# A change to a kernel

A Trainium2 kernel in Tile for eight cores. Each change is traced through the code before it is run; then its result is given, and at the end why.

## The inputs

From the reference program:

~~~python
kernel_name = 'mk_xattn_ffn_d1_seqx_r8_01d8c2'
~~~

The reference program's inputs, by name, type and shape, before any split over the cores:

~~~text
x: bfloat16 [1, 1024, 128]
ctx_1024: bfloat16 [1, 6404, 128]
L0_xattn_Wk: bfloat16 [128, 128]
L0_xattn_Wv: bfloat16 [128, 128]
L0_xattn_bv: bfloat16 [128]
L0_xattn_Wq: bfloat16 [128, 128]
L0_xattn_bq: bfloat16 [128]
L0_xattn_Wo: bfloat16 [128, 128]
L0_xattn_bo: bfloat16 [128]
L0_ffn_wqkv: bfloat16 [2, 128, 1536]
L0_ffn_q_scale: bfloat16 [2, 64]
L0_ffn_k_scale: bfloat16 [2, 64]
L0_ffn_wo: bfloat16 [2, 512, 128]
L0_ffn_ln_g: bfloat16 [2, 128]
L0_ffn_ln_b: bfloat16 [2, 128]
L0_ffn_w1: bfloat16 [2, 128, 682]
L0_ffn_b1: bfloat16 [2, 682]
L0_ffn_w2: bfloat16 [2, 341, 128]
L0_ffn_b2: bfloat16 [2, 128]
~~~

## The kernel

This version passes the check below. Parts that the changes do not touch are left out, as marked.

~~~python
import numpy as np
import ml_dtypes
from concourse import mybir, bass
from concourse.bass_isa import ReduceOp
BF = mybir.dt.bfloat16
F32 = mybir.dt.float32
A = mybir.AluOpType
AX = mybir.AxisListType.X
ET = mybir.EngineType
AF = mybir.ActivationFunctionType
G = [list(range(8))]
ASET = "natural_log_exp_and_others"
NEG = -1e30
NK = 6400
# ... lines 15 to 20 left out
class Cols:
    def __init__(self):
        self.parts, self.at, self.n = [], {}, 0
    def add(self, name, arr):
        a = np.zeros((128, arr.shape[1]), np.float32)
        a[: arr.shape[0]] = arr
        self.at[name] = (self.n, arr.shape[1])
# ... lines 28 to 31 left out
def rope(t0, n):
# ... lines 33 to 36 left out
    base = (half + 0.4 * 64) / (1.4 * 64)
    base = np.concatenate([base, base])[:, None]
    s = base ** (t[None, :] / 32.0)
    sg = np.concatenate([-np.ones(32), np.ones(32)])[:, None]
# ... lines 41 to 47 left out
def tables():
    c1 = Cols()
    c1.add("ident", np.eye(128))
    c2 = Cols()
    c2.add("cmat", np.eye(128) - 1.0 / 128)
    c2.add("jmat", np.full((128, 128), 1.0 / 128))
    k, q = np.arange(127)[:, None], np.arange(127)[None, :]
    c2.add("maskb", np.where((q >= k) & (q - k <= 64), 0.0, NEG))
    ind = np.zeros((128, 8, 16))
    sel = np.zeros((16, 8, 128))
    for s in range(2):
        for c in range(4):
            for p in range(2):
                ind[p * 64 : p * 64 + 64, 4 * s + c, 8 * s + 2 * c + p] = 1.0
                sel[8 * s + 2 * c + p, 4 * s + c, p * 64 : p * 64 + 64] = 1.0
    c2.add("ind", ind.reshape(128, 128))
    b = rope(1, 127)
    aq, ak = rope(-1, 2), rope(-65, 66)
    c2.add("rb", np.concatenate([b[0], b[2], b[1], b[3]], axis=1))
    c2.add("ra", np.concatenate([aq[0], ak[2], aq[1], ak[3]], axis=1))
    per = np.zeros((8, 128, 67), np.float32)
    kt, qt = np.arange(-65, 1)[:, None], np.arange(-1, 65)[None, :]
    ok = (qt >= kt) & (qt - kt <= 64)
# ... lines 71 to 77 stand in the diff
def kernel(tc, ins, outs):
    nc = tc.nc
    x, ctx, out = ins["x"], ins["ctx_1024"], outs[0]
    pe, dve, act, pool, sp = nc.tensor, nc.vector, nc.scalar, nc.gpsimd, nc.sync
    c1, c2, per, sel = tables()
    t1 = nc.inline_tensor(c1.array(), name="tab_one")
    t2 = nc.inline_tensor(c2.array(), name="tab_two")
    t4 = nc.inline_tensor(sel, name="tab_sel")
    t3 = nc.inline_tensor(per, name="tab_core")
    pid = sp.partition_id()
    pid_p = pool.partition_id()
    with tc.sbuf_pool(name="sb", bufs=1) as sb, tc.sbuf_pool(name="wk", bufs=2) as wk:
        cur = [sb]
        def T(shape, name, dt=BF):
            return cur[-1].tile(shape, dt, name=name)
        def mm(out, lhsT, rhs, start, stop=True):
            return pe.matmul(out, lhsT, rhs, start=start, stop=stop, skip_group_check=True)
        xo = T([128, 128], "xo")
        cx = T([128, 25, 260], "cx")
        cx4 = T([4, 130], "cx4")
        wqk = T([128, 2, 128], "wqk")
# ... lines 99 to 101 left out
        k3 = T([128, 67], "k3")
        k4 = T([16, 1024], "k4")
        bq = T([128, 1], "bq")
# ... lines 105 to 107 left out
        b2r = T([1, 2, 128], "b2r")
        wqkv = T([128, 2, 1536], "wqkv")
        wo = T([128, 2, 4, 128], "wo")
        w1 = T([128, 2, 684], "w1")
        w2 = T([114, 2, 3, 128], "w2")
        zero = T([128, 512], "zero")
        dve.memset(zero[:], 0.0)
# ... lines 115 to 117 left out
        dve.memset(w1[:, :, 682:684], 0.0)
        dve.memset(b1r[:, :, 682:684], 0.0)
        dve.memset(w2[96:114, :, 2], 0.0)
        cxv = ctx[0, 0:NK].rearrange("(p b s) d -> p b (s d)", p=128, s=2)
        def ctx_in(b0, b1):
# ... lines 123 to 131 stand in the diff
        for i, n in enumerate(["L0_xattn_bv", "L0_xattn_bo"]):
            pool.dma_start(out=vec[i : i + 1], in_=ins[n][:].unsqueeze(0))
        pool.dma_start(out=vec[2:4], in_=ins["L0_ffn_ln_g"][:, :])
        pool.dma_start(out=vec[4:6], in_=ins["L0_ffn_ln_b"][:, :])
        pool.dma_start(out=qk2[:, 0], in_=ins["L0_ffn_q_scale"][:, :])
        pool.dma_start(out=qk2[:, 1], in_=ins["L0_ffn_k_scale"][:, :])
        pool.dma_start(out=cx4[:, 0:128], in_=ctx[0, NK : NK + 4])
        sp.dma_start(out=wvo[:, 0], in_=ins["L0_xattn_Wv"][:, :])
        sp.dma_start(out=wvo[:, 1], in_=ins["L0_xattn_Wo"][:, :])
        ctx_in(10, 17)
        ctx_in(17, 25)
        sp.dma_start(out=k2[:], in_=t2[:])
        sp.dma_start(out=k3[:], in_=t3[bass.ds(pid, 1)].rearrange("o p c -> (o p) c"))
        sp.dma_start(out=k4[:], in_=t4[:])
        pool.dma_start(out=b1r[:, :, 0:682], in_=ins["L0_ffn_b1"][:, :].unsqueeze(0))
        pool.dma_start(out=b2r[:], in_=ins["L0_ffn_b2"][:, :].unsqueeze(0))
        for l in range(2):
            sp.dma_start(out=wqkv[:, l], in_=ins["L0_ffn_wqkv"][l])
            sp.dma_start(out=wo[:, l], in_=ins["L0_ffn_wo"][l].rearrange("(c p) d -> p c d", p=128))
            sp.dma_start(out=w1[:, l, 0:682], in_=ins["L0_ffn_w1"][l])
            sp.dma_start(out=w2[:, l, 0:2], in_=ins["L0_ffn_w2"][l, 0:228].rearrange("(c p) d -> p c d", p=114))
            sp.dma_start(out=w2[0:113, l, 2], in_=ins["L0_ffn_w2"][l, 228:341])
        def C(name, rows=128):
            t, cc = (k1, c1) if name in c1.at else (k2, c2)
            o, n = cc.at[name]
            return t[0:rows, o : o + n]
        ident, cmat, jmat = (C(n) for n in ("ident", "cmat", "jmat"))
        ones = T([128, 128], "ones")
        dve.memset(ones[:], 1.0)
        eps5 = T([128, 1], "eps5", F32)
        dve.memset(eps5[:], 1e-5)
# ... lines 163 to 166 left out
        mv = T([128, 2], "mv", F32)
        cxT = T([128, NK + 4], "cxT")
        qT = T([128, 128], "qT")
        xT32 = T([128, 128], "xT32", F32)
        xTb = T([128, 128], "xTb")
        mvo = T([128, 128], "mvo")
        mvoc = T([128, 128], "mvoc")
        cols = T([128, 8], "cols", F32)
        colb = T([128, 8], "colb")
        qsc = T([128, 8], "qsc", F32)
        tabB = T([128, 2, 508], "tabB")
        tabA = T([128, 2, 136], "tabA")
        mkB = T([127, 2, 127], "mkB")
        mkA = T([66, 2, 66], "mkA")
        wrot = T([128, 2, 16, 64], "wrot")
        woC = T([128, 2, 2, 4, 128], "woC")
# ... lines 183 to 186 left out
        prev = (pid_p + 7) % 8
        early = T([1, 1], "early")
        pool.tensor_copy(out=early[:], in_=ones[0:1, bass.ds(prev, 1)])
        def cross(ps, tag, safe, steps=()):
            steps = list(steps)
# ... lines 192 to 205 stand in the diff
                    a = 4 * g + i
                    mm(S[:, i], cxT[:, a * 128 : a * 128 + 128], qT[:], i == 0)
                return S
            def expo(S, g):
                P = wk.tile([128, 4, 128], BF, name="P", bufs=4)
                n = size(g)
                act.activation(out=P[:, 0:n], in_=S[:, 0:n], func=AF.Exp)
# ... lines 213 to 218 left out
            def score4():
                S4 = big()
                mm(S4[0:4, 0], cxT[:, NK : NK + 4], qT[:], True)
                return S4
            def value4(P4):
                mm(pu[:, 1:130], P4[:], cx4[:, 0:129], False, False)
            P4 = wk.tile([4, 128], BF, name="P4", bufs=1)
# ... lines 226 to 232 stand in the diff
                Ps[1] = expo(score(1), 1)
                flip(3)
                for g in range(13):
                    if g < 11:
                        Ps[g + 2] = expo(score(g + 2), g + 2)
                    if g < 9:
                        flip(g + 4)
                    if g == 8:
                        pt = ps.tile([128, 4, 128], BF, name="tr", bufs=2)
                        pe.transpose(pt[:, 0, 0:4], cx4[:, 0:128], ident[0:4, 0:4])
                        dve.tensor_copy(out=cxT[:, NK : NK + 4], in_=pt[:, 0, 0:4])
                    if g == 9:
                        S4 = score4()
                        act.activation(out=P4[:], in_=S4[0:4, 0], func=AF.Exp)
# ... lines 247 to 255 stand in the diff
            else:
                sf = T([128, 52, 128], "sf", F32)
                mx = T([128, 128], "mx", F32)
                ma = T([128, 128], "ma", F32)
                S4 = score4()
# ... lines 261 to 263 left out
                for g in range(13):
                    S = score(g)
                    for i in range(size(g)):
                        dve.tensor_copy(out=sf[:, 4 * g + i], in_=S[:, i])
                        dve.tensor_tensor(out=mx[:], in0=mx[:], in1=sf[:, 4 * g + i], op=A.max)
                pool.partition_all_reduce(ma[:], mx[:], 128, ReduceOp.max)
                dve.tensor_tensor(out=sf[0:4, 50], in0=sf[0:4, 50], in1=ma[0:4], op=A.subtract)
                act.activation(out=P4[:], in_=sf[0:4, 50], func=AF.Exp)
                value4(P4)
                for g in range(13):
                    P = wk.tile([128, 4, 128], BF, name="P", bufs=4)
                    for i in range(size(g)):
                        a = 4 * g + i
                        dve.tensor_tensor(out=sf[:, a], in0=sf[:, a], in1=ma[:], op=A.subtract)
                        act.activation(out=P[:, i], in_=sf[:, a], func=AF.Exp)
                    value(P, g)
            dve.tensor_reduce(out=dn[:], in_=pu[:, 0:130:129], axis=AX, op=A.add)
# ... lines 281 to 283 left out
            dve.tensor_scalar(out=un[:], in0=pu[:, 1:129], scalar1=rd[:], scalar2=None, op0=A.mult)
            put = ps.tile([128, 4, 128], BF, name="tr", bufs=2)
            pe.transpose(put[:, 0], un[:], ident)
            u = T([128, 128], f"uf{tag}")
            dve.tensor_copy(out=u[:], in_=put[:, 0])
            if not safe:
# ... lines 290 to 292 left out
        with tc.psum_pool(name="ps1", bufs=1) as ps:
            sm = lambda shape, dt=F32: ps.tile(shape, dt, name="misc", bufs=1)
            pdum = ps.tile([128, 512], F32, name="U")
            def warm(n):
                for _ in range(n):
                    mm(pdum[:, 0:128], zero[:, 0:128], zero[:, 0:128], True)
# ... lines 299 to 302 left out
            rs = T([128, 1], "rs", F32)
            xn = T([128, 128], "xn")
            xnT = T([128, 128], "xnT")
            def queries():
                dve.bn_stats(out=st[:], in_=xo[:])
                dve.bn_aggr(out=mv[:], in_=st[:])
                act.activation(out=rs[:], in_=mv[:, 1:2], func=AF.Ln, bias=eps5[:])
# ... lines 310 to 317 stand in the diff
                dve.tensor_copy(out=xnT[:], in_=px[:])
                pq = sm([128, 128])
                mm(pq[:], mk[:], xnT[:], True)
                dve.tensor_scalar(out=qT[:], in0=pq[:], scalar1=bk[:], scalar2=None, op0=A.add)
            steps = []
# ... lines 323 to 333 left out
            flag32 = T([128, 1], "flag32", F32)
            @steps.append
            def _():
                v = sm([128, 134], BF)
                pe.transpose(v[:, 0:6], vec[:], ident[0:6, 0:6])
                pe.transpose(v[:, 6:134], wvo[:, 1], ident)
                def then():
                    dve.tensor_copy(out=cols[:, 0:6], in_=v[:, 0:6])
                    dve.tensor_copy(out=woT[:], in_=v[:, 6:134])
                    dve.tensor_copy(out=colb[:, 0:6], in_=cols[:, 0:6])
                return then
            @steps.append
            def _():
                def then():
                    dve.tensor_reduce(out=woTs[:], in_=woT[:], axis=AX, op=A.add)
                    dve.tensor_scalar(out=woTs[:], in0=woTs[:], scalar1=1.0 / 128, scalar2=None, op0=A.mult)
                    dve.tensor_scalar(out=woTc[:], in0=woT[:], scalar1=woTs[:], scalar2=None, op0=A.subtract)
                return then
            @steps.append
            def _():
# ... lines 354 to 361 left out
            def _():
# ... lines 363 to 372 left out
            def _():
# ... lines 374 to 380 left out
            def _():
# ... lines 382 to 391 left out
            def _():
# ... lines 393 to 401 left out
            def _():
# ... lines 403 to 409 left out
            def tabs(eng, l, i):
                s = qsc[:, 2 * i + l : 2 * i + l + 1]
                eng.tensor_scalar(out=tabB[:, l, i * 127 : i * 127 + 127], in0=C("rb")[:, i * 127 : i * 127 + 127], scalar1=s, scalar2=None, op0=A.mult)
                o = [0, 2, 68, 70][i]
                n = [2, 66, 2, 66][i]
                eng.tensor_scalar(out=tabA[:, l, o : o + n], in0=C("ra")[:, o : o + n], scalar1=s, scalar2=None, op0=A.mult)
            def masks(eng, l):
                eng.tensor_scalar(out=mkB[:, l], in0=C("maskb", 127), scalar1=shf[0:127, l : l + 1], scalar2=None, op0=A.add)
                eng.tensor_scalar(out=mkA[:, l], in0=k3[0:66, 0:66], scalar1=shf[0:66, l : l + 1], scalar2=None, op0=A.add)
            @steps.append
            def _():
                return lambda: (tabs(dve, 0, 1), masks(dve, 0))
            @steps.append
            def _():
                return lambda: (tabs(dve, 0, 2), tabs(dve, 0, 3))
            def rotated(l):
                src = wqkv[:, l, 0:1024].rearrange("p (h f d) -> p h f d", h=16, f=2)
                dst = wrot[:, l].rearrange("p h (f d) -> p h f d", f=2)
                for hf in range(2):
                    pool.tensor_copy(out=dst[:, :, hf], in_=src[:, :, 1 - hf])
            def wocentre(l):
                wv = wo[:, l].rearrange("p c (f d) -> p c f d", f=2)
                acc = T([128, 4, 2, 32], f"wacc{l}", F32)
                wsum = acc[:, :, :, 0]
                h = 32
                while h:
                    a, b = (wv[:, :, :, 0:32], wv[:, :, :, 32:64]) if h == 32 else (acc[:, :, :, 0:h], acc[:, :, :, h : 2 * h])
                    pool.tensor_tensor(out=acc[:, :, :, 0:h], in0=a, in1=b, op=A.add)
                    h //= 2
                wsn = T([128, 4, 2], f"wsn{l}", F32)
                pool.tensor_scalar(out=wsn[:], in0=wsum, scalar1=-1.0 / 128, scalar2=None, op0=A.mult)
                for f in range(2):
                    bc = wsn[:, :, f].unsqueeze(2).to_broadcast([128, 4, 64])
                    pool.tensor_tensor(out=woC[:, l, f, :, f * 64 : f * 64 + 64], in0=wo[:, l, :, f * 64 : f * 64 + 64], in1=bc, op=A.add)
# ... lines 444 to 501 stand in the diff
                    nb = T([16, n], name)
                    act.activation(out=nb[:], in_=nf[:, 0:n], func=AF.Exp, scale=-0.5, bias=rnb[0:16])
                    return nb
# ... lines 505 to 625 stand in the diff
                    for i in range(3):
# ... lines 627 to 667 stand in the diff
                        gy = T([128, 1], "gy", F32)
# ... lines 669 to 681 stand in the diff
                        mm(pf[:, a], ones[0:1, 0:64], b2r[0:1, 1], False, False)
# ... lines 683 to 689 stand in the diff
                inc = cc.remote_dma_broadcast_einops(ev[:], fin[:], remote_sem=r, repeat="R p f -> S p R f")
                cc.wait_inc(r, inc, acquire=[ev[:]])
            sp.dma_start(out=out[0].rearrange("(r p a) d -> p r (a d)", p=64, a=2), in_=ev[:, :, 0:256])
            return ev
        def submax(S):
            ar = lambda o, i: pool.partition_all_reduce(o, i, 128, ReduceOp.max)
            res = []
            for name, n, c0, w in (("B", 127, 0, 127), ("A", 66, 254, 66)):
                s = wk.tile([128, 2, 2 * w], F32, name=f"s{name}", bufs=1)
                m = wk.tile([128, 2, 2 * w], F32, name=f"m{name}", bufs=1)
                dve.memset(s[:], NEG)
                dve.tensor_copy(out=s[0:n], in_=S[0:n, :, c0 : c0 + 2 * w])
                ar(m[:].rearrange("p e c -> p (e c)"), s[:].rearrange("p e c -> p (e c)"))
                res.append((s, m, n, w))
            (sB, mB, nB, wB), (sA, mA, nA, wA) = res
            ov = lambda t, w, a: t[:].rearrange("p e (c q) -> p e c q", q=w)[:, :, :, a : a + 64]
            for e in range(2):
                dve.tensor_tensor(out=ov(mB, 127, 0)[:, e], in0=ov(mB, 127, 0)[:, e], in1=ov(mA, 66, 2)[:, e], op=A.max)
                dve.tensor_copy(out=ov(mA, 66, 2)[:, e], in_=ov(mB, 127, 0)[:, e])
            for s, m, n, w in res:
# ... lines 710 to 716 stand in the diff
            dve.tensor_scalar(out=bad[:], in0=cnt[:], scalar1=FLAG_AT, scalar2=None, op0=A.is_lt)
        reg = nc.values_load(bad[0:1, 0:1], min_val=0, max_val=1)
        with tc.If(reg > 0):
            us = T([128, 128], "us")
            with tc.psum_pool(name="ps3", bufs=1) as ps, tc.sbuf_pool(name="sb3", bufs=1) as sb3:
                cur.append(sb3)
                dve.tensor_copy(out=us[:], in_=cross(ps, "s", True)[:])
            with tc.psum_pool(name="ps4", bufs=1) as ps, tc.sbuf_pool(name="sb4", bufs=1) as sb4:
                cur[-1] = sb4
                layers(ps, us, "s", True)
~~~

## The check

Each version is built for the chip and then run in the instruction-level simulator with its race detector on. The run must end, and the outputs must be finite and agree with the reference within bounds. A version can fail by a data race, a semaphore race, a deadlock, NaN or inf, wrong values, a read of memory that it has not written, or a refusal by the build. The simulator fills memory that was never written with NaN and refuses most reads of bytes that still belong to an earlier tile. Tile gives a tile its slot at its first write; tiles of one tag take their slots in the order in which the code first writes them, while other ready work may be reordered; a deadlock over slots is found when the kernel is built. The race detector takes semaphore waits and drains, with what follows from them, as order. Queue order serves between TensorE's matmuls and transposes, except in the row-tile case below; on another engine it does not order a compute instruction's write after an earlier compute instruction's read, whatever the distance. It also counts as data races, when nothing orders them, two engines on one PSUM bank and 32-partition quadrant, reads included; two matmuls from different row tiles of one tiling mode into one bank and quadrant; and two Pool instructions in which different Q7 cores both read or both write the same 16 partitions, the cores being counted from each operand's start partition. A wait on an engine's compute instruction covers its earlier compute instructions. Most reads of SBUF or PSUM bytes last written under another tensor's name are refused, padding included.

## Change 1, to the kernel above

~~~diff
--- before.py
+++ after.py
@@ -71,7 +71,7 @@
     for r in range(8):
         m = ok & ~((kt < 0) & (qt >= 0)) if r == 0 else ok
         per[r, :66, :66] = np.where(m, 0.0, NEG)
-        per[r, :, 66] = 0.0 if r == 0 else 1.0
+        per[r, :, 66] = 0.0 if r == 7 else 1.0
     return c1, c2, per.astype(ml_dtypes.bfloat16), sel.reshape(16, 1024).astype(ml_dtypes.bfloat16)
 def input_shard_spec():
     return {"x": (None, ("core_a", "core_b", "hbm"), None)}
@@ -123,9 +123,9 @@
             sp.dma_start(out=cx[:, b0:b1, 2:258], in_=cxv[:, b0:b1])
         sp.dma_start(out=xo[:], in_=x[0])
         act.dma_start(out=k1[:], in_=t1[:])
-        sp.dma_start(out=wqk[:, 0], in_=ins["L0_xattn_Wq"][:, :])
         sp.dma_start(out=wqk[:, 1], in_=ins["L0_xattn_Wk"][:, :])
-        act.dma_start(out=bq[:], in_=ins["L0_xattn_bq"][:].unsqueeze(1))
+        act.dma_start(out=wqk[:, 0], in_=ins["L0_xattn_Wq"][:, :])
+        pool.dma_start(out=bq[:], in_=ins["L0_xattn_bq"][:].unsqueeze(1))
         act.preload_act_table_set(ASET)
         ctx_in(0, 4)
         ctx_in(4, 10)
@@ -192,14 +192,14 @@
             pu = ps.tile([128, 512], F32, name="U")
             big = lambda: ps.tile([128, 4, 128], F32, name="S", bufs=4)
             size = lambda g: min(4, 50 - 4 * g)
-            def flip(g):
+            def flip(g, copy=dve.tensor_copy):
                 pt = ps.tile([128, 4, 128], BF, name="tr", bufs=2)
                 n = size(g)
                 for i in range(n):
                     a = 4 * g + i
                     o = 2 + 128 * (a % 2)
                     pe.transpose(pt[:, i], cx[:, a // 2, o : o + 128], ident)
-                dve.tensor_copy(out=cxT[:, g * 512 : g * 512 + n * 128], in_=pt[:, 0:n].rearrange("p a k -> p (a k)"))
+                copy(out=cxT[:, g * 512 : g * 512 + n * 128], in_=pt[:, 0:n].rearrange("p a k -> p (a k)"))
             def score(g):
                 S = big()
                 for i in range(size(g)):
@@ -226,7 +226,7 @@
             pre = lambda: None
             if not safe:
                 queries()
-                flip(0)
+                flip(0, act.copy)
                 flip(1)
                 Ps = {0: expo(score(0), 0)}
                 flip(2)
@@ -247,9 +247,10 @@
                     value(Ps.pop(g), g)
                     if g == 10:
                         value4(P4)
-                    if steps and g >= 2:
-                        pre()
-                        pre = steps.pop(0)() or (lambda: None)
+                    if steps:
+                        for _ in range(2 if g >= 6 else 1):
+                            pre()
+                            pre = (steps.pop(0)() if steps else None) or (lambda: None)
                 pre()
                 while steps:
                     steps.pop(0)()()
@@ -310,8 +311,8 @@
                 act.activation(out=rs[:], in_=rs[:], func=AF.Exp, scale=-0.5)
                 mm(pm[:, 0:128], wqk[:, 0], wqk[:, 1], True)
                 mm(pm[:, 128:129], wqk[:, 1], bq[:], False)
+                dve.tensor_scalar(out=xn[:], in0=xo[:], scalar1=mv[:, 0:1], scalar2=rs[:], op0=A.subtract, op1=A.mult)
                 dve.tensor_scalar(out=mk[:], in0=pm[:, 0:128], scalar1=128.0 ** -0.5, scalar2=None, op0=A.mult)
-                dve.tensor_scalar(out=xn[:], in0=xo[:], scalar1=mv[:, 0:1], scalar2=rs[:], op0=A.subtract, op1=A.mult)
                 px = sm([128, 128], BF)
                 pe.transpose(px[:], xn[:], ident)
                 dve.tensor_scalar(out=bk[:], in0=pm[:, 128:129], scalar1=128.0 ** -0.5, scalar2=None, op0=A.mult)
@@ -444,58 +445,68 @@
                     pool.tensor_copy(out=woC[:, l, f, :, (1 - f) * 64 : (1 - f) * 64 + 64], in_=bc)
             rotated(0)
             wocentre(0)
-            rotated(1)
-            wocentre(1)
             with tc.manual_schedule(engines={ET.PE, ET.DVE, ET.Activation}):
                 warm(NDUM)
                 u = cross(ps, "f", False, steps)
+        def later():
+            rotated(1)
             for i in range(4):
                 tabs(pool, 1, i)
             masks(pool, 1)
+            wocentre(1)
         def layers(ps, u, tag, safe):
             pr2 = lambda: ps.tile([128, 2, 512], F32, name="pr", bufs=2)
-            p1 = lambda shape, dt=F32: ps.tile(shape, dt, name="nb", bufs=2)
-            pO = lambda shape, dt=F32: ps.tile(shape, dt, name="o", bufs=2)
-            phc = p1([128, 128])
-            mm(phc[:], cmat, xTb[:], True)
-            mm(phc[:], mvoc[:], u[:], False)
-            px2 = pO([128, 128])
-            mm(px2[:], mvo[:], u[:], True)
-            def rstd(hc, pv, n):
+            p1 = lambda: ps.tile([128, 512], F32, name="nb", bufs=2)
+            pO = lambda: ps.tile([128, 512], F32, name="o", bufs=2)
+            def fill(t, n):
+                if not safe:
+                    for _ in range(n):
+                        mm(t, zero[:, 0:128], zero[:, 0 : t.shape[-1]], True)
+            def rstd(hc, pv, nf):
                 sq = wk.tile([128, 128], BF, name="lsq")
-                act.activation(out=sq[:, 0:n], in_=hc, func=AF.Square)
-                mm(pv, jmat, sq[:, 0:n], True)
+                act.activation(out=sq[:], in_=hc, func=AF.Square)
+                fill(pv, nf)
+                mm(pv, jmat, sq[:], True)
                 r = wk.tile([128, 128], F32, name="lr")
-                act.activation(out=r[:, 0:n], in_=pv, func=AF.Ln, bias=eps5[:])
-                act.activation(out=r[:, 0:n], in_=r[:, 0:n], func=AF.Exp, scale=-0.5)
+                act.activation(out=r[:], in_=pv, func=AF.Ln, bias=eps5[:])
+                act.activation(out=r[:], in_=r[:], func=AF.Exp, scale=-0.5)
                 return r
-            r0 = rstd(phc[:], p1([128, 128])[:], 128)
+            phc = p1()[:, 0:128]
+            mm(phc, cmat, xTb[:], True)
+            mm(phc, mvoc[:], u[:], False)
+            px2 = pO()[:, 0:128]
+            r0 = rstd(phc, p1()[:, 0:128], 3)
+            mm(px2, mvo[:], u[:], True)
             z = T([128, 128], f"z0{tag}", F32)
             hB = T([128, 128], f"hB0{tag}")
+            pay = T([128, 66], f"pay0{tag}")
             dve.memset(hB[0:64, 127:128], 0.0)
+            dve.memset(pay[0:64, 65:66], 0.0)
+            fl = flag32[:]
+            dve.scalar_tensor_tensor(out=pay[64:128, :], in0=phc[64:128, 62:128], scalar=fl[64:128], in1=r0[64:128, 62:128], op0=A.mult, op1=A.mult)
+            dve.scalar_tensor_tensor(out=pay[0:64, 0:65], in0=phc[0:64, 63:128], scalar=fl[0:64], in1=r0[0:64, 63:128], op0=A.mult, op1=A.mult)
             dve.tensor_tensor(out=hB[64:128, 0:128], in0=phc[64:128], in1=r0[64:128], op=A.mult)
             dve.tensor_tensor(out=hB[0:64, 0:127], in0=phc[0:64, 1:128], in1=r0[0:64, 1:128], op=A.mult)
-            dve.tensor_tensor(out=z[:], in0=phc[:], in1=r0[:], op=A.mult)
+            def z0():
+                dve.tensor_tensor(out=z[:], in0=phc, in1=r0[:], op=A.mult)
             x2 = T([128, 128], f"x2{tag}", F32)
-            dve.tensor_tensor(out=x2[:], in0=px2[:], in1=xT32[:], op=A.add)
             for l in range(2):
                 hal = T([128, 8, 66], f"hal{l}{tag}")
                 with tc.collective(replica_groups=G, shared_outs=[hal[:]], sems=1) as cc:
                     (r,) = cc.sems
-                    inc = cc.remote_dma_broadcast_einops(hal[:], hB[:, 62:128], remote_sem=r, repeat="R p f -> S p R f")
+                    inc = cc.remote_dma_broadcast_einops(hal[:], pay[:], remote_sem=r, repeat="R p f -> S p R f")
                     cc.wait_inc(r, inc, acquire=[hal[:]])
                 hA = T([128, 66], f"hA{l}{tag}")
-                pool.tensor_scalar(out=hA[:], in0=hal[:, bass.ds(prev, 1)].rearrange("p o f -> p (o f)"), scalar1=flag32[:], scalar2=None, op0=A.mult)
-                pool.tensor_copy(out=hA[0:64, 65:66], in_=z[0:64, 0:1])
                 wr = wrot[:, l].rearrange("p h d -> p (h d)")
-                def project(dst, h, c, q0, nq, k0, nk):
-                    o = 0
-                    for w in (wqkv[:, l], wr):
-                        for (wc, h0, hn) in ((c * 128, q0, nq), (512 + c * 128, k0, nk)):
-                            mm(dst[:, o : o + hn], w[:, wc : wc + 128], h[:, h0 : h0 + hn], o == 0)
-                            o += hn
+                wd = wqkv[:, l]
                 ind = C("ind").rearrange("p (i r) -> p i r", i=8)
                 sel = k4[:].rearrange("p (i r) -> p i r", i=8)
+                def project(dst, h, c, spans):
+                    o = 0
+                    for w in (wd, wr):
+                        for base, (h0, hn) in zip((0, 512), spans):
+                            mm(dst[:, o : o + hn], w[:, base + c * 128 : base + c * 128 + 128], h[:, h0 : h0 + hn], o == 0)
+                            o += hn
                 def invnorm(pn, n, name):
                     nf = wk.tile([16, 127], F32, name="nf")
                     act.activation(out=nf[:, 0:n], in_=pn, func=AF.Ln, scale=float(2.0 ** 30), bias=lnb[0:16])
@@ -505,121 +516,190 @@
                 rotB = T([128, 4, 254], f"rotB{l}{tag}")
                 qkB = T([128, 4, 254], f"qkB{l}{tag}")
                 sqB = T([128, 4, 254], f"sqB{l}{tag}")
-                pnB = p1([16, 127])
+                tdB = T([128, 4, 254], f"tdB{l}{tag}")
+                crB = T([128, 4, 254], f"crB{l}{tag}")
+                trB = T([128, 4, 254], f"trB{l}{tag}")
+                bc2 = lambda t: t.unsqueeze(1).to_broadcast([128, 2, 254])
+                prs = []
                 for j in range(2):
                     pr = pr2()
+                    prs.append(pr)
                     for jj in range(2):
-                        project(pr[:, jj], hB, 2 * j + jj, 0, 127, 0, 127)
-                    act.activation(out=sqB[:, 2 * j : 2 * j + 2], in_=pr[:, :, 0:254], func=AF.Square)
-                    t = wk.tile([128, 2, 508], BF, name="t")
-                    dve.tensor_tensor(out=t[:], in0=pr[:, :, 0:508], in1=tabB[:, l].unsqueeze(1).to_broadcast([128, 2, 508]), op=A.mult)
-                    (pool if j == 0 and l == 0 else dve).tensor_tensor(out=rotB[:, 2 * j : 2 * j + 2], in0=t[:, :, 0:254], in1=t[:, :, 254:508], op=A.add)
-                    for jj in range(2):
-                        c = 2 * j + jj
-                        mm(pnB[:], ind[:, c], sqB[:, c, 0:127], c == 0)
-                        mm(pnB[:], ind[:, 4 + c], sqB[:, c, 127:254], False)
-                nbB = invnorm(pnB[:], 127, f"nbB{l}{tag}")
-                pv = pO([128, 512])
-                mm(pv[0:127], hB[:, 0:127], wqkv[:, l, 1024:1536], True)
-                vB = T([128, 512], f"vB{l}{tag}")
-                act.copy(out=vB[0:127], in_=pv[0:127])
+                        project(pr[:, jj], hB, 2 * j + jj, ((0, 127), (0, 127)))
+                pv = pO()
+                mm(pv[0:127], hB[:, 0:127], wd[:, 1024:1536], True)
+                if l == 0:
+                    z0()
+                for j in range(2):
+                    pr, js = prs[j], slice(2 * j, 2 * j + 2)
+                    act.activation(out=sqB[:, js], in_=pr[:, :, 0:254], func=AF.Square)
+                    dve.tensor_tensor(out=tdB[:, js], in0=pr[:, :, 0:254], in1=bc2(tabB[:, l, 0:254]), op=A.mult)
+                    act.copy(out=crB[:, js], in_=pr[:, :, 254:508])
+                pool.tensor_tensor(out=trB[:, 0:2], in0=crB[:, 0:2], in1=bc2(tabB[:, l, 254:508]), op=A.mult)
+                pool.tensor_copy(out=hA[0:64, 65:66], in_=z[0:64, 0:1])
+                pool.tensor_copy(out=hA[64:128, :], in_=hal[64:128, bass.ds(prev, 1)].rearrange("p o f -> p (o f)"))
+                pool.tensor_copy(out=hA[0:64, 0:65], in_=hal[0:64, bass.ds(prev, 1), 0:65].rearrange("p o f -> p (o f)"))
+                pnB = p1()
+                pbc0, S0 = p1(), None
+                fill(pbc0[:, 0:508], 2)
+                for c in range(4):
+                    mm(pnB[0:16, 0:127], ind[:, c], sqB[:, c, 0:127], c == 0)
+                    mm(pnB[0:16, 0:127], ind[:, 4 + c], sqB[:, c, 127:254], False)
+                    if c == 1:
+                        fill(pbc0[:, 0:128], 3)
+                nbB = invnorm(pnB[0:16, 0:127], 127, f"nbB{l}{tag}")
+                dve.tensor_tensor(out=trB[:, 2:4], in0=crB[:, 2:4], in1=bc2(tabB[:, l, 254:508]), op=A.mult)
+                dve.tensor_tensor(out=rotB[:, 2:4], in0=tdB[:, 2:4], in1=trB[:, 2:4], op=A.add)
+                dve.tensor_tensor(out=rotB[:, 0:2], in0=tdB[:, 0:2], in1=trB[:, 0:2], op=A.add)
                 prA = pr2()
                 for c in range(4):
                     o = (c % 2) * 136
-                    for i, (w, wc, h0, hn) in enumerate(((wqkv[:, l], c * 128, 64, 2), (wqkv[:, l], 512 + c * 128, 0, 66), (wr, c * 128, 64, 2), (wr, 512 + c * 128, 0, 66))):
+                    for i, (w, wc, h0, hn) in enumerate(((wd, c * 128, 64, 2), (wd, 512 + c * 128, 0, 66), (wr, c * 128, 64, 2), (wr, 512 + c * 128, 0, 66))):
                         mm(prA[:, c // 2, o : o + hn], w[:, wc : wc + 128], hA[:, h0 : h0 + hn], i == 0 and c % 2 == 0)
                         o += hn
                 vwA = prA[:, :, 0:272].rearrange("p b (c f) -> p b c f", c=2)
                 sqA = T([128, 4, 68], f"sqA{l}{tag}")
                 act.activation(out=sqA[:].rearrange("p (b c) f -> p b c f", b=2), in_=vwA[:, :, :, 0:68], func=AF.Square)
+                def spread(p, j):
+                    for jj in range(2):
+                        c = 2 * j + jj
+                        o = jj * 254
+                        mm(p[:, o : o + 127], sel[:, c], nbB[:], jj == 0)
+                        mm(p[:, o + 127 : o + 254], sel[:, 4 + c], nbB[:], False)
+                def scale(p, j):
+                    js = slice(2 * j, 2 * j + 2)
+                    dve.scalar_tensor_tensor(out=qkB[:, js], in0=p[:, 0:508].rearrange("p (c f) -> p c f", c=2), scalar=1e12, in1=rotB[:, js], op0=A.min, op1=A.mult)
+                maskB = C("maskb", 127) if safe else mkB[:, l]
+                maskA = k3[0:66, 0:66] if safe else mkA[:, l]
+                def views(S, e):
+                    return (S[0:127, e, 0:254].rearrange("p (c q) -> p c q", c=2), S[0:66, e, 254:386].rearrange("p (c q) -> p c q", c=2))
+                def mask(S):
+                    for e in range(2):
+                        SB, SA = views(S, e)
+                        mm(SB, ident[0:127, 0:127], maskB.unsqueeze(1).to_broadcast([127, 2, 127]), True)
+                        mm(SA, ident[0:66, 0:66], maskA.unsqueeze(1).to_broadcast([66, 2, 66]), False)
+                def scoreB(S, cp):
+                    for j in range(2):
+                        for e in range(2):
+                            rr = slice(e * 64, e * 64 + 64)
+                            c = 2 * cp + j
+                            mm(views(S, e)[0][:, j], qkB[rr, c, 127:254], qkB[rr, c, 0:127], False)
+                def scoreA(S, cp):
+                    for j in range(2):
+                        for q0, q1 in ((0, 2), (2, 66)):
+                            for e in range(2):
+                                rr = slice(e * 64, e * 64 + 64)
+                                c = 2 * cp + j
+                                mm(views(S, e)[1][:, j, q0:q1], qkA[rr, c, 2:68], qkA[rr, c, 0:2] if q0 == 0 else qkB[rr, c, 0:64], False)
+                spread(pbc0, 0)
+                scale(pbc0, 0)
+                S0 = pr2()
+                mask(S0)
+                pbc1 = p1()
+                spread(pbc1, 1)
+                scale(pbc1, 1)
+                pnA = prA[0:16, 0, 300:366]
+                for c in range(4):
+                    mm(pnA, ind[:, 4 + c], sqA[:, c, 2:68], False)
+                for c in range(4):
+                    mm(pnA[:, 64:66], ind[:, c], sqA[:, c, 0:2], False)
+                nbA = invnorm(pnA, 66, f"nbA{l}{tag}")
+                pva = pO()
+                mm(pva[0:66], hA[:], wd[:, 1024:1536], True)
                 tA = T([128, 4, 136], f"tA{l}{tag}")
                 for b in range(2):
                     dve.tensor_tensor(out=tA[:, 2 * b : 2 * b + 2], in0=vwA[:, b], in1=tabA[:, l].unsqueeze(1).to_broadcast([128, 2, 136]), op=A.mult)
                 rotA = T([128, 4, 68], f"rotA{l}{tag}")
                 dve.tensor_tensor(out=rotA[:], in0=tA[:, :, 0:68], in1=tA[:, :, 68:136], op=A.add)
-                pnA = p1([16, 66])
+                vB = T([128, 512], f"vB{l}{tag}")
+                act.copy(out=vB[0:127], in_=pv[0:127])
+                scoreB(S0, 0)
+                pbcA = p1()
+                qkA = T([128, 4, 68], f"qkA{l}{tag}")
                 for c in range(4):
-                    mm(pnA[:], ind[:, 4 + c], sqA[:, c, 2:68], c == 0)
-                for c in range(4):
-                    mm(pnA[:, 64:66], ind[:, c], sqA[:, c, 0:2], False)
-                nbA = invnorm(pnA[:], 66, f"nbA{l}{tag}")
-                pva = pO([128, 512])
-                mm(pva[0:66], hA[:], wqkv[:, l, 1024:1536], True)
-                vA = T([128, 512], f"vA{l}{tag}")
-                act.copy(out=vA[0:66], in_=pva[0:66])
-                for j in range(2):
-                    pbc = p1([128, 2, 254])
-                    for jj in range(2):
-                        c = 2 * j + jj
-                        mm(pbc[:, jj, 0:127], sel[:, c], nbB[:], jj == 0)
-                        mm(pbc[:, jj, 127:254], sel[:, 4 + c], nbB[:], False)
-                    dve.scalar_tensor_tensor(out=qkB[:, 2 * j : 2 * j + 2], in0=pbc[:], scalar=1e12, in1=rotB[:, 2 * j : 2 * j + 2], op0=A.min, op1=A.mult)
-                qkA = T([128, 4, 68], f"qkA{l}{tag}")
-                pbc = p1([128, 4, 68])
-                for c in range(4):
-                    mm(pbc[:, c, 0:2], sel[:, c], nbA[:, 64:66], c == 0)
-                    mm(pbc[:, c, 2:68], sel[:, 4 + c], nbA[:], False)
-                dve.scalar_tensor_tensor(out=qkA[:], in0=pbc[:], scalar=1e12, in1=rotA[:], op0=A.min, op1=A.mult)
-                ao = T([128, 4, 129], f"ao{l}{tag}")
-                maskB = C("maskb", 127) if safe else mkB[:, l]
-                maskA = k3[0:66, 0:66] if safe else mkA[:, l]
-                for cp in range(2):
-                    S = pr2()
-                    for e in range(2):
-                        SB = S[0:127, e, 0:254].rearrange("p (c q) -> p c q", c=2)
-                        SA = S[0:66, e, 254:386].rearrange("p (c q) -> p c q", c=2)
-                        mm(SB, ident[0:127, 0:127], maskB.unsqueeze(1).to_broadcast([127, 2, 127]), True)
-                        mm(SA, ident[0:66, 0:66], maskA.unsqueeze(1).to_broadcast([66, 2, 66]), False)
-                        rr = slice(e * 64, e * 64 + 64)
-                        for j in range(2):
-                            c = 2 * cp + j
-                            mm(SB[:, j], qkB[rr, c, 127:254], qkB[rr, c, 0:127], False)
-                        for j in range(2):
-                            c = 2 * cp + j
-                            mm(SA[:, j, 0:2], qkA[rr, c, 2:68], qkA[rr, c, 0:2], False)
-                            mm(SA[:, j, 2:66], qkA[rr, c, 2:68], qkB[rr, c, 0:64], False)
+                    o = c * 68
+                    mm(pbcA[:, o : o + 2], sel[:, c], nbA[:, 64:66], c == 0)
+                    mm(pbcA[:, o + 2 : o + 68], sel[:, 4 + c], nbA[:], False)
+                dve.scalar_tensor_tensor(out=qkA[:], in0=pbcA[:, 0:272].rearrange("p (c f) -> p c f", c=4), scalar=1e12, in1=rotA[:], op0=A.min, op1=A.mult)
+                S1 = pr2()
+                mask(S1)
+                scoreB(S1, 1)
+                def expB(S):
                     PB = wk.tile([128, 2, 254], BF, name="PB")
+                    act.activation(out=PB[0:127], in_=S[0:127, :, 0:254], func=AF.Exp)
+                    return PB
+                def expA(S):
                     PA = wk.tile([128, 2, 132], BF, name="PA")
-                    if safe:
-                        eB, eA = submax(S)
-                    else:
-                        eB, eA = S[0:127, :, 0:254], S[0:66, :, 254:386]
-                    act.activation(out=PB[0:127], in_=eB, func=AF.Exp)
-                    act.activation(out=PA[0:66], in_=eA, func=AF.Exp)
-                    po = pO([128, 2, 129])
-                    pd = pO([128, 2, 129])
+                    act.activation(out=PA[0:66], in_=S[0:66, :, 254:386], func=AF.Exp)
+                    return PA
+                def sumB(po, pd, PB, cp):
                     for e in range(2):
                         rr = slice(e * 64, e * 64 + 64)
                         mm(pd[rr, :, 2:129], ones[0:127, 0:64], PB[0:127, e].rearrange("p (c q) -> p c q", c=2), True, False)
-                        mm(pd[rr, :, 0:66], ones[0:66, 0:64], PA[0:66, e].rearrange("p (c q) -> p c q", c=2), False)
+                    for j in range(2):
+                        for e in range(2):
+                            rr = slice(e * 64, e * 64 + 64)
+                            hd = (2 * (2 * cp + j) + e) * 64
+                            mm(po[rr, j, 2:129], vB[0:127, hd : hd + 64], PB[0:127, e, j * 127 : j * 127 + 127], j == 0, False)
+                def sumA(po, pd, PA, cp):
                     for e in range(2):
                         rr = slice(e * 64, e * 64 + 64)
-                        for j in range(2):
+                        mm(pd[rr, :, 0:66], ones[0:66, 0:64], PA[0:66, e].rearrange("p (c q) -> p c q", c=2), False)
+                    for j in range(2):
+                        for e in range(2):
+                            rr = slice(e * 64, e * 64 + 64)
                             hd = (2 * (2 * cp + j) + e) * 64
-                            mm(po[rr, j, 2:129], vB[0:127, hd : hd + 64], PB[0:127, e, j * 127 : j * 127 + 127], j == 0, False)
                             mm(po[rr, j, 0:66], vA[0:66, hd : hd + 64], PA[0:66, e, j * 66 : j * 66 + 66], False)
+                ao = T([128, 4, 129], f"ao{l}{tag}")
+                def normal(po, pd, cp):
                     rdn = wk.tile([128, 2, 129], F32, name="rdn")
-                    act.activation(out=rdn[:], in_=pd[:], func=AF.Ln)
+                    act.activation(out=rdn[:], in_=pd, func=AF.Ln)
                     act.activation(out=rdn[:], in_=rdn[:], func=AF.Exp, scale=-1.0)
-                    dve.tensor_tensor(out=ao[:, 2 * cp : 2 * cp + 2], in0=po[:], in1=rdn[:], op=A.mult)
+                    dve.tensor_tensor(out=ao[:, 2 * cp : 2 * cp + 2], in0=po, in1=rdn[:], op=A.mult)
                     if not safe:
                         gk = wk.tile([128, 258], BF, name="gk")
                         pool.tensor_scalar(out=gk[:], in0=rdn[:].rearrange("p a b -> p (a b)"), scalar1=1e20, scalar2=None, op0=A.is_le)
                         pool.tensor_tensor(out=good[:], in0=good[:], in1=gk[:], op=A.mult)
-                phc = p1([128, 128])
+                vA = T([128, 512], f"vA{l}{tag}")
+                v2 = lambda t: t[:, 0:258].rearrange("p (c q) -> p c q", c=2)
+                if safe:
+                    scoreA(S0, 0)
+                    scoreA(S1, 1)
+                    act.copy(out=vA[0:66], in_=pva[0:66])
+                    for cp, S in enumerate((S0, S1)):
+                        eB, eA = submax(S)
+                        PB = wk.tile([128, 2, 254], BF, name="PB")
+                        PA = wk.tile([128, 2, 132], BF, name="PA")
+                        act.activation(out=PB[0:127], in_=eB, func=AF.Exp)
+                        act.activation(out=PA[0:66], in_=eA, func=AF.Exp)
+                        po, pd = v2(pO()), v2(pO())
+                        sumB(po, pd, PB, cp)
+                        sumA(po, pd, PA, cp)
+                        normal(po, pd, cp)
+                else:
+                    PB0 = expB(S0)
+                    act.copy(out=vA[0:66], in_=pva[0:66])
+                    PB1 = expB(S1)
+                    scoreA(S0, 0)
+                    scoreA(S1, 1)
+                    PA0 = expA(S0)
+                    PA1 = expA(S1)
+                    po0, pd0 = v2(pO()), v2(pO())
+                    po1, pd1 = v2(p1()), v2(p1())
+                    sumB(po0, pd0, PB0, 0)
+                    sumA(po0, pd0, PA0, 0)
+                    sumB(po1, pd1, PB1, 1)
+                    sumA(po1, pd1, PA1, 1)
+                    normal(po0, pd0, 0)
+                    normal(po1, pd1, 1)
+                    if l == 0:
+                        later()
+                phc = pO()[:, 0:128]
                 mm(phc[:, 1:128], cmat, hB[:, 0:127], True, False)
                 mm(phc[:, 0:1], cmat, hA[:, 65:66], False, False)
                 for c in range(4):
-                    mm(phc[:], woC[:, l, 0, c], ao[:, c, 1:129], False, False)
-                    mm(phc[:], woC[:, l, 1, c], ao[:, c, 0:128], False, c == 3)
-                rl = rstd(phc[:], p1([128, 128])[:], 128)
-                pwo = pO([128, 128])
-                for c in range(4):
-                    mm(pwo[:], wo[:, l, c], ao[:, c, 1:129], c == 0, c == 3)
-                hn = wk.tile([128, 128], BF, name="hn")
-                dve.scalar_tensor_tensor(out=hn[:], in0=phc[:], scalar=cols[:, 2 + l : 3 + l], in1=rl[:, 0:128], op0=A.mult, op1=A.mult)
-                xp = T([128, 128], f"xp{l}{tag}", F32)
-                dve.tensor_tensor(out=xp[:], in0=pwo[:], in1=z[:], op=A.add)
+                    mm(phc, woC[:, l, 0, c], ao[:, c, 1:129], False, False)
+                    mm(phc, woC[:, l, 1, c], ao[:, c, 0:128], False, c == 3)
                 lbb = colb[:, 4 + l : 5 + l].to_broadcast([128, 128])
                 ph = pr2()
                 for g in (1, 0):
@@ -627,41 +707,52 @@
                         wc = g * HID + i * 114
                         mm(ph[0:114, g, i * 128 : i * 128 + 128], w1[:, l, wc : wc + 114], lbb, i == 0, False)
                         mm(ph[0:114, g, i * 128 : i * 128 + 128], b1r[0:1, l, wc : wc + 114], ones[0:1, :], False, False)
+                rl = rstd(phc, pO()[:, 0:128], 0)
+                pwo = p1()[:, 0:128]
+                for c in range(4):
+                    mm(pwo, wo[:, l, c], ao[:, c, 1:129], c == 0, c == 3)
+                xp = T([128, 128], f"xp{l}{tag}", F32)
+                if l == 0:
+                    dve.tensor_tensor(out=xp[:], in0=pwo, in1=z[:], op=A.add)
+                    dve.tensor_tensor(out=x2[:], in0=px2, in1=xT32[:], op=A.add)
+                else:
+                    dve.tensor_tensor(out=z[:], in0=z[:], in1=x2[:], op=A.add)
+                    dve.tensor_tensor(out=xp[:], in0=pwo, in1=z[:], op=A.add)
+                xh_ = T([128, 128], f"xh{l}{tag}")
+                dve.tensor_copy(out=xh_[:], in_=xp[:])
+                hn = wk.tile([128, 128], BF, name="hn")
+                dve.scalar_tensor_tensor(out=hn[:], in0=phc, scalar=cols[:, 2 + l : 3 + l], in1=rl[:], op0=A.mult, op1=A.mult)
+                xl = T([128, 128], f"xl{l}{tag}")
+                dve.tensor_tensor(out=xl[:], in0=xp[:], in1=xh_[:], op=A.subtract)
                 for g in (1, 0):
                     for i in range(3):
                         wc = g * HID + i * 114
                         mm(ph[0:114, g, i * 128 : i * 128 + 128], w1[:, l, wc : wc + 114], hn[:], False, True)
                 ge = wk.tile([114, 3, 128], BF, name="ge")
-                gl = act.activation(out=ge[:], in_=ph[0:114, 1, 0:384].rearrange("p (i t) -> p i t", i=3), func=AF.Gelu)
-                if l == 0:
-                    pl = act.preload_act_table_set(ASET)
-                    tc.add_manual_dep(pl.ins, gl.ins.name, mybir.DependencyInfo(mybir.DependencyClass.NoSync, mybir.DependencyReason.DATA), reason="table after gelu")
+                act.activation(out=ge[:], in_=ph[0:114, 1, 0:384].rearrange("p (i t) -> p i t", i=3), func=AF.Gelu)
                 ac = wk.tile([114, 3, 128], BF, name="ac")
                 dve.tensor_tensor(out=ac[:], in0=ph[0:114, 0, 0:384].rearrange("p (i t) -> p i t", i=3), in1=ge[:], op=A.mult)
                 if l == 0:
-                    xr = xp
-                else:
-                    xr = T([128, 128], f"xr{tag}", F32)
-                    dve.tensor_tensor(out=xr[:], in0=xp[:], in1=x2[:], op=A.add)
-                xh_ = T([128, 128], f"xh{l}{tag}")
-                dve.tensor_copy(out=xh_[:], in_=xr[:])
-                xl = T([128, 128], f"xl{l}{tag}")
-                dve.tensor_tensor(out=xl[:], in0=xr[:], in1=xh_[:], op=A.subtract)
-                if l == 0:
-                    pz = p1([128, 128])
-                    mm(pz[:], ident, xh_[:], True, False)
-                    mm(pz[:], ident, xl[:], False, False)
-                    mm(pz[:], b2r[0:1, 0], ones[0:1, :], False, False)
+                    pz = p1()[:, 0:128]
+                    mm(pz, ident, xh_[:], True, False)
+                    mm(pz, ident, xl[:], False, False)
+                    mm(pz, b2r[0:1, 0], ones[0:1, :], False, False)
                     for i in range(3):
-                        mm(pz[:], w2[:, l, i], ac[:, i], False, i == 2)
+                        mm(pz, w2[:, l, i], ac[:, i], False, i == 2)
                     hB = T([128, 128], f"hB1{tag}")
+                    pay = T([128, 66], f"pay1{tag}")
                     dve.memset(hB[0:64, 127:128], 0.0)
+                    dve.memset(pay[0:64, 65:66], 0.0)
+                    act.activation(out=pay[0:64, 0:65], in_=pz[0:64, 63:128], func=AF.Copy, scale=fl[0:64])
+                    dve.tensor_scalar(out=pay[64:128], in0=pz[64:128, 62:128], scalar1=fl[64:128], scalar2=None, op0=A.mult)
                     act.copy(out=hB[0:64, 0:127], in_=pz[0:64, 1:128])
                     dve.tensor_copy(out=hB[64:128, 0:128], in_=pz[64:128])
+                    act.preload_act_table_set(ASET)
                     z = T([128, 128], f"z1{tag}", F32)
-                    dve.tensor_copy(out=z[:], in_=pz[:])
+                    dve.tensor_copy(out=z[:], in_=pz)
                 else:
                     fin = T([64, 258], f"fin{tag}")
+                    dve.memset(fin[:, 256:258], 0.0)
                     if not safe:
                         gm = T([128, 1], "gm", F32)
                         dve.tensor_reduce(out=gm[:], in_=good[:], axis=AX, op=A.min)
@@ -669,13 +760,10 @@
                         dve.tensor_reduce(out=gy[:], in_=gx[:], axis=AX, op=A.min)
                         gz = T([128, 1], "gz")
                         dve.tensor_tensor(out=gz[:], in0=gm[:], in1=gy[:], op=A.mult)
-                        pg = p1([64, 1])
-                        mm(pg[:], ones[:, 0:64], gz[:], True)
-                        dve.tensor_copy(out=fin[:, 256:257], in_=pg[:])
-                        dve.memset(fin[:, 257:258], 0.0)
-                    else:
-                        dve.memset(fin[:, 256:258], 0.0)
-                    pf = p1([64, 2, 128])
+                        pg = pO()[0:64, 0:1]
+                        mm(pg, ones[:, 0:64], gz[:], True)
+                        dve.tensor_copy(out=fin[:, 256:257], in_=pg)
+                    pf = p1()[0:64, 0:256].rearrange("p (a d) -> p a d", a=2)
                     for a in range(2):
                         mm(pf[:, a], xh_[:, a::2], ident, a == 0, False)
                         mm(pf[:, a], xl[:, a::2], ident, False, False)
@@ -683,7 +771,7 @@
                     for a in range(2):
                         for i in range(3):
                             mm(pf[:, a], ac[:, i, a::2], w2[:, l, i], False, i == 2)
-                    dve.tensor_copy(out=fin[:, 0:256], in_=pf[:].rearrange("p a d -> p (a d)"))
+                    dve.tensor_copy(out=fin[:, 0:256], in_=pf.rearrange("p a d -> p (a d)"))
             ev = T([64, 8, 258], f"ev{tag}")
             with tc.collective(replica_groups=G, shared_outs=[ev[:]], sems=1) as cc:
                 (r,) = cc.sems
@@ -710,7 +798,8 @@
                 dve.tensor_tensor(out=s[:], in0=s[:], in1=m[:], op=A.subtract)
             return sB[0:127], sA[0:66]
         with tc.psum_pool(name="ps2", bufs=1, reuse_waits="tile") as ps:
-            ev = layers(ps, u, "f", False)
+            with tc.manual_schedule(engines={ET.PE, ET.DVE, ET.Activation}):
+                ev = layers(ps, u, "f", False)
             cnt = T([1, 1], "cnt", F32)
             dve.tensor_reduce(out=cnt[:], in_=ev[0:1, :, 256], axis=AX, op=A.add)
             bad = T([1, 1], "bad", mybir.dt.int32)
~~~

### Trace

1. Hunks in order.
- Core flag: the zero column moves from core 0 to core 7 (`per[r, :, 66]`).
- Loads: `wqk[:, 0]` moves to the ACT queue, `bq` to the Pool queue.
- `flip` takes a copy function; `flip(0, act.copy)`.
- Steps loop: one step per trip, two from g = 6.
- `queries`: `xn` moves above `mk`.
- `rotated(1)`, `wocentre(1)`, `tabs`, `masks` for layer 1 move into `later()`.
- `layers`: rewritten with `p1` (tag "nb", 2 slots), `pO` (tag "o", 2 slots), `pr2` (tag "pr", 2 slots of 2 banks), a new `pay`, `pnA` placed inside `prA`, split scores, and a later `x2`.
- Tail: `pg`, `pf` get new tags or views, and the memset of `fin` moves up.
- The fast call to `layers` now sits in `manual_schedule` for PE, DVE and Activation.

2. Flag. Does the halo still get zeroed at the sequence edge? Receiver r reads `hal[..., prev]` with prev = (r + 7) % 8, so core 0 reads the payload of core 7. The sender now multiplies by `fl`: `in0=phc[64:128, 62:128], scalar=fl[64:128]`, which is 0 on core 7 only. The multiply by `flag32` in `hA` is gone, so it is applied once. `pay[0:64, 0:65]` takes phc columns 63..127, which equals `hB[0:64, 62:127]` because hB is shifted by one there. `pay[0:64, 65]` is memset and `hA[0:64, 65]` comes from `z[0:64, 0:1]`. Values agree with the old halo.

3. Loads and `flip`. `wqk` and `bq` keep their names and whole extents; Tile adds the semaphores. `act.copy` may read PSUM and write bf16 SBUF. In the loop, `steps.pop(0)() if steps else None` guards an empty list, and each pass calls the previous `pre` before taking the next "misc" tile. From g = 6 the second pass repeats that order, so the one "misc" slot is read in code order before it is rewritten. The bodies of several steps are left out, so what they consume stays unseen here.

4. PSUM space in `ps2`. "pr" is 2 x 2 banks, "nb" is 2 and "o" is 2: 4 + 2 + 2 = 8 banks, the whole of PSUM as the Trainium skill's PSUM page states it. No spare slot exists for any tag.

5. `pnA = prA[0:16, 0, 300:366]`, all matmuls with start False. Is there a clear beforehand? `prA` bank 0 gets start at c = 0, i = 0, with 128 output partitions. By the PSUM page, that clears the bank's bits over all four quadrants. Columns 0..271 are then written, while 300..365 stay clear, so the first write there overwrites and later ones add. The c = 2 start falls in bank 1. The sums are sound.

6. Tag "nb", layer 0. Tile 1 is `phc`, tile 2 the variance. Tile 2 frees at the ACT Ln of `r0`. `pbc0` is written first by `fill(pbc0[:, 0:508], 2)` and takes that slot. `pnB` needs `phc` freed, whose last reader is `z0()`, on DVE after the payload and hB instructions and before `tdB`; it needs only `r0`. So `pnB` proceeds. `pbc1` follows the Ln of `pnB`, `pbcA` follows `scale(pbc0, 0)`. No hold-up.

7. Tag "pr". The two projections, then `prA` after the `j = 0` reads, `S0` after the `j = 1` reads. `S1` needs `prA` released: its readers are `sqA`, the Ln of `pnA` and the two `tA` instructions. On DVE those come after the two `scale` calls, whose inputs PE wrote earlier than `mask(S1)`. No cycle.

8. Tag "o", layer 0, in order of first writes.
- o1 = `px2`, written by `mm(px2, mvo[:], u[:], True)`.
- o2 = `pv`, the V projection.
- o3 = `pva`: both slots are taken. `pv` is read once, by `act.copy(out=vB[0:127], in_=pv[0:127])`, which ACT reaches after `nbA`; `nbA` needs only PE work before `pva`. So `pva` gets the slot of `pv`.
- o4 and o5 = `po0, pd0 = v2(pO()), v2(pO())`. In `sumB` the first write goes to `pd`, then to `po`. `pva` is freed by `act.copy(out=vA[0:66], in_=pva[0:66])`, before `PB1`. So `pd0` takes that slot.
- `po0` needs the other slot, which still belongs to `px2`.

9. When is `px2` last read? The old code read it right after writing, with `x2` next to `z`. Now the only reader is `dve.tensor_tensor(out=x2[:], in0=px2, in1=xT32[:], op=A.add)`, after `xp` in the `l == 0` branch. DVE is listed in `manual_schedule(engines={ET.PE, ET.DVE, ET.Activation})`, so its code order holds. Ahead of that read on DVE stand:
- `dve.tensor_tensor(out=ao[...], in0=po, ...)` in `normal(po0, pd0, 0)`, which needs `po0`;
- `dve.tensor_tensor(out=xp[:], in0=pwo, ...)`, which needs `pwo`, written on PE from `ao`.

On PE, the write of `po0` stands ahead of `pwo`. Hence `po0` on PE waits for the slot of `px2`; that waits for `x2` on DVE; `x2` waits behind the `ao` product; that product waits for `po0`. This is a closed cycle.

10. Could another slot serve `po0`? `pd0` is held until the Ln in `normal`, and that Ln needs the matmuls of `sumA` into `pd0`, which stand on PE behind the first write of `po0`. The tag has `bufs=2`, and step 4 shows all eight banks assigned. Only moving `x2` ahead on DVE would free `px2`, and the listed engines keep code order. The cross-attention block used the same context manager, but there each held tile is read before the next write of its tag, or its last reader does not stand behind that write.

11. Remaining places. In layer 1, `px2` is gone and `po0`/`pd0` would follow `pva` and the earlier tiles. The `safe` body is built outside the manual schedule, where `x2`, needing only `px2` and `xT32`, is ready early and may be taken early. `later()` writes `wrot`, `tabA`, `mkB` and `woC` for l = 1 before the layer-1 readers in code order. `fin[:, 256:258]` is memset before the one-column overwrite. The preload of the `ASET` table set is in code order on ACT after the Gelu. None of these yields an earlier fault.

12. Weighing. The slot cycle over tag "o" in layer 0 of the fast path is certain under the kept orders of PE and DVE, and is met while slots are assigned, so at build. No competing fault comes before it. The forecast is that the build will report a deadlock. The reservation is that the context manager might let DVE take `x2` early, which nothing printed suggests.

Verdict before the run: it deadlocks (chance of passing: 8 in 100).

### Result

The version deadlocked.

~~~text
concourse.bass_interp.DeadlockException: Deadlock detected!
Tile o_776 (needed by I-782, InstMatmult from kernel.py::94) is waiting for a slot of tag 'o' (without tag= or offset=, a tile's tag is its name) of pool 'ps2' (bufs=2); all of that tag's slots are held by o_581, o_777.
If the tiles on a line above must be live at the same time, raise bufs= for their tag or give some of them another tag.
Core 0, ins I-783, InstMatmult from kernel.py::94 deadlocked waiting for instruction I-782, InstMatmult from kernel.py::94 to start in instruction I-783
Core 0, ins I-784, InstMatmult from kernel.py::94 deadlocked waiting for instruction I-783, InstMatmult from kernel.py::94 to start in instruction I-784
~~~

## Trying a fix

Steps 8 to 10 found this fault. In the message, `o_776` is `po0`, whose first write is I-782; slot holder `o_581` is `px2`, and `o_777` is `pd0`. The repair must put the only reader of `px2` ahead of the `ao` product on DVE.

~~~diff
--- before.py
+++ after.py
@@ -531,4 +531,5 @@
                 if l == 0:
                     z0()
+                    dve.tensor_tensor(out=x2[:], in0=px2, in1=xT32[:], op=A.add)
                 for j in range(2):
                     pr, js = prs[j], slice(2 * j, 2 * j + 2)
@@ -715,5 +716,4 @@
                 if l == 0:
                     dve.tensor_tensor(out=xp[:], in0=pwo, in1=z[:], op=A.add)
-                    dve.tensor_tensor(out=x2[:], in0=px2, in1=xT32[:], op=A.add)
                 else:
                     dve.tensor_tensor(out=z[:], in0=z[:], in1=x2[:], op=A.add)
~~~

After `z0()`, `x2` needs only `px2` and `xT32`, both made earlier, so the slot is free before `po0`; later "o" and "nb" tiles follow readers already issued. No space is added. The risk is a hidden fault: `pool.tensor_copy(out=hA[64:128, :], ...)` starts at partition 64, so its Q7 cores 0 to 3 read partitions which cores 4 to 7 read in the preceding `trB` product, with no visible wait between. That weighs heavily. Chance of passing: 55 in 100.

The patched version passed the check.

The pass confirms that reading `px2` before `tdB` ends the slot cycle, though it was not run on a chip. The patch cures the fault and gives up only the late place of `x2`; on DVE, `tdB` now stands behind it. The try's "must put" is too strong: `mm(px2, mvo[:], u[:], True)` could instead be issued in layer 0 after the `pwo` matmuls (not run). The feared Pool race was not reported; nothing shows why.

## Why change 1 failed

The deciding rule, from the message and the code: a tile keeps its slot until its last use, read or write, has finished, and here `manual_schedule` keeps PE, DVE and Activation in code order. In the first kernel `px2` was read beside `z`, ahead of the layer loop, and `layers` ran outside `manual_schedule`, so that read stood behind nothing that needed a later tile of the tag.

On a chip. The build stops while the instructions are being ordered, so no program exists and nothing reaches a chip.

The trace in hindsight. The forecast was right. Step 9, using step 8's slot order, decided it by the real cause.

Step 10 goes too far in "Only moving `x2` ahead on DVE would free `px2`" if that is read as the only repair: `px2` could also be written later. Putting that write just after the matmuls into `po0` would not be enough with `x2` left late, for `px2` and `phc` would then hold both slots when `rstd` asks for its tile, while `x2` still waits behind `xp`. It would have to follow the variance matmul of `rstd` as well (not run).

Step 10's remark that in cross-attention "each held tile is read before the next write of its tag" rests partly on left-out lines, as most step bodies are not printed; the forecast does not need it. Step 11's remark on the `safe` body, that `x2` "may be taken early", is a guess about the scheduler; in the patched version `x2` stands early in code order there too.

The result settles step 12's reservation: DVE did not take `x2` early.

To carry over. When a change delays the only read of a PSUM tile, or puts a block under `manual_schedule`, list that tag's tiles by first write and check that each holder's last reader does not sit, in kept engine order, behind something that needs the new tile.
